# A change to a kernel

A Trainium2 kernel in raw Bass. Each change is traced through the code before it is run; then its result is given, and at the end why.

## The inputs

From the reference program:

~~~python
kernel_name = 'mk_flamingo_gated_d2_seqx_r4_ec4d10'
~~~

The reference program's inputs, by name, type and shape:

~~~text
x: float32 [4, 1024, 256]
ctx_1024: float32 [4, 77, 256]
mask_BxSxS2_bk0: bool [4, 1024, 77]
mask_1x1xSxS2_bk0: bool [1, 1, 1024, 77]
g_xattn: float32 [2]
g_ffn: float32 [2]
L0_xattn_Wq: float32 [256, 256]
L0_xattn_Wk: float32 [256, 256]
L0_xattn_Wv: float32 [256, 256]
L0_ffn_A: float32 [6, 100, 16]
L0_ffn_B: float32 [6, 16, 256]
L0_ffn_w_gate: float32 [256, 6]
L0_ffn_wt_w: float32 [256, 256]
L0_ffn_wt_b: float32 [256]
L0_ffn_wd_w: float32 [256, 256]
L0_ffn_wd_b: float32 [256]
L0_ffn_scale: float32 [1]
L1_xattn_Wv: float32 [16, 16]
L1_xattn_Wk: float32 [16, 16]
L1_xattn_Wq: float32 [16, 16]
L1_xattn_Wo: float32 [256, 256]
L1_xattn_bo: float32 [256]
L1_ffn_g_info: float32 [12, 2, 256]
L1_ffn_W_qkv: float32 [256, 768]
L1_ffn_W_proj: float32 [256, 256]
L1_ffn_b_proj: float32 [256]
~~~

## The kernel

This version passes the check below. Parts that the changes do not touch are left out, as marked.

~~~python
from contextlib import ExitStack
import numpy as np
import concourse.bass as bass
from concourse import mybir
F32 = mybir.dt.float32
BF16 = mybir.dt.bfloat16
U8 = mybir.dt.uint8
ALU = mybir.AluOpType
ACT = mybir.ActivationFunctionType
AX = mybir.AxisListType.X
B, S, C = 4, 1024, 256
KX = 77
# ... lines 13 to 15 left out
P = 128
T = B * S
NT = T // P
NC = T // 512
TB = S // P
UNITS = B * 4
# ... lines 22 to 25 left out
SR = 96
NEG_ROW, POS_ROW, MAX_ROW = 96, 97, 98
def build_program(nc, ins, out):
    ctx = ExitStack()
    with ctx:
        def sb(name, shape, dt=F32):
            return ctx.enter_context(nc.sbuf_tensor(name, shape, dt))
        def sem(name):
            return ctx.enter_context(nc.semaphore(name))
        X = sb("X", [P, NT, C])
# ... lines 36 to 45 left out
        identF = sb("identF", [P, P])
        identB = sb("identB", [P, P], BF16)
        gates = sb("gates", [P, 4])
        small = sb("small", [P, 544])
        ps = ctx.enter_context(nc.psum_tensor("ps", [P, 4096], F32))
        def bank(i, n=1):
            return ps[:, 512 * i:512 * (i + n)]
        W = sb("W", [P, 4608])
        at = [0]
# ... lines 55 to 82 left out
        R2f = R2[:, :]
# ... lines 84 to 169 left out
        SR1 = SR + 4
        K1s = R2f[0:SR1, 0:2464].bitcast(BF16).rearrange("p (h n) -> p h n", h=H)
        V1a = R2f[0:KX, 2464:4512].rearrange("p (b h d) -> p b h d", b=B, h=H)
# ... lines 173 to 178 stand in the diff
        kpart = R5[:, 1232:2156].bitcast(BF16).rearrange("p (a j n) -> p a j n", a=3, j=2)
# ... lines 180 to 182 left out
        Xs = [v.bitcast(BF16).rearrange("p (j n) -> p j n", j=4)
              for v in (R4[0:SR1, 0:2048], R5[0:SR1, 0:2048], R5[0:SR1, 2048:4096])]
# ... lines 185 to 191 stand in the diff
        s_k1 = sem("ctx_keys_product")
# ... lines 193 to 203 left out
        s_pm = sem("part_m")
        s_pl = sem("part_l")
        s_pw = [sem(f"parts_written{n}") for n in range(2)]
        s_xs = [sem(f"x_stack_loaded{n}") for n in range(3)]
        s_mp = sem("max1_product")
# ... lines 209 to 214 stand in the diff
        s_pv = sem("values1_product")
        s_oc = sem("out1_copied")
        s_ot1 = sem("out1_transposed")
# ... lines 218 to 223 left out
        s_wo = sem("projected")
# ... lines 225 to 232 stand in the diff
                TURNS1.append(("half", half_in(m)))
            TURNS1 += [("score", 4 * m + j) for j in range(4)]
        def bank_of(what, n):
            return bank(4 + TURNS1.index((what, n)) % 3)
        QP = nc.dram_tensor("q_parts", (3, B * C, S), BF16).ap()
        KP = nc.dram_tensor("k_parts", (3, B * C, S), BF16).ap()
        MR = nc.dram_tensor("max_rows", (2, 16, P), BF16).ap()
# ... lines 240 to 242 left out
        On2 = R1[:, :].rearrange("p (k u n) -> p k (u n)", u=UNITS, k=TB)
# ... lines 244 to 247 left out
        QST = [v.bitcast(BF16).rearrange("p (j n) -> p j n", j=4) for v in (R2[:, 0:2048], R2[:, 4096:6144])]
        KST = [v.bitcast(BF16).rearrange("p (j n) -> p j n", j=4) for v in (R2[:, 2048:4096], R2[:, 6144:8192])]
# ... lines 250 to 258 left out
        PR = W[:, 0:4096].rearrange("p (u j n) -> p u j n", u=2, j=4)
        XNf = XN[:, :, :, :].rearrange("p u i c -> p (u i c)")
        Oe2 = XNf[:, 0:1024].rearrange("p (u n) -> p u n", u=2)
        mro = XNf[0:16, 1024:1152].bitcast(BF16).rearrange("p (u n) -> p u n", u=2)
# ... lines 263 to 283 left out
        cls = sm2[:, 312:440].rearrange("p (k i) -> p k i", k=4)
        tmp32 = sm2[:, 440:472]
        mm2 = sm2[:, 472:474]
        mmr = sm2[0:2, 474:475]
        mmd = sm2[0:2, 476:478]
        ones2 = sm2[0:2, 480:608]
# ... lines 290 to 298 left out
        MX = sm2[:, 728:760].rearrange("p (u q j) -> p u q j", u=2, q=4)
# ... lines 300 to 326 left out
        s_smt = sem("sim_products_transposed")
# ... lines 328 to 336 stand in the diff
        s_rq = sem("register_scores")
# ... lines 338 to 347 left out
        s_one = sem("max_row_factor_set")
# ... lines 349 to 355 stand in the diff
        s_oe2 = sem("out2_copied")
# ... lines 357 to 362 left out
        SIM_READ, CLS_DONE = 2, 23
# ... lines 364 to 374 stand in the diff
            for a in left[:n]:
                PROLOGUE.append(("tile", a))
                if a == 15:
                    PROLOGUE.append(("rows", 0))
            del left[:n]
        add_tiles(2)
        for b in range(B):
# ... lines 382 to 386 left out
            PROLOGUE.append(("register values", b))
            add_tiles(1)
            PROLOGUE.append(("register sum", b))
# ... lines 390 to 408 stand in the diff
        def _(sp):
# ... lines 410 to 413 left out
            for dst, src in ((ctxT, ins["ctxT"]), (wk0, ins["wk0T"]), (wq0, ins["wq0"]), (wv0, ins["wv0T"])):
                sp.dma_start(dst, src.rearrange("(j p) n -> p j n", p=P)).then_inc(s_w0, 16)
# ... lines 416 to 419 left out
            for i, n in enumerate(("g_xattn", "g_ffn")):
                sp.dma_start(graw[:, 2 * i:2 * i + 2],
                             ins[n].rearrange("(a n) -> a n", a=1).to_broadcast([P, 2])).then_inc(s_g, 16)
# ... lines 423 to 432 left out
            sp.dma_start(fscale, ins["scale"].rearrange("(a n) -> a n", a=1).to_broadcast([P, 1])).then_inc(s_wf, 16)
            sp.dma_start(wo1[:, :, :], ins["wo1T"].rearrange("(j p) n -> p j n", p=P)).then_inc(s_w1, 16)
            sp.dma_start(wproj[:, :, :], ins["wproj"].rearrange("(j p) n -> p j n", p=P)).then_inc(s_w1, 16)
            sp.dma_start(bo1[:, :], ins["bo1"].rearrange("(a n) -> a n", a=1).to_broadcast([P, C])).then_inc(s_w1, 16)
            sp.dma_start(bp2[:, :], ins["bproj"].rearrange("(a n) -> a n", a=1).to_broadcast([P, C])).then_inc(s_w1, 16)
# ... lines 438 to 477 left out
            for c in range(NC):
                rows = slice(C * (c // 2), C * (c // 2) + C)
# ... lines 480 to 511 left out
            def load_max_class_rows(u, j):
                src = CRu.rearrange("k u t -> u k t")[u]
                for t in range(2):
                    v = slice(64 * t + CLS_ROW, 64 * t + MROWS)
                    for g in range(2):
                        sp.dma_start(QMP[j][g][v].rearrange("p (j n) -> p j n", j=2),
                                     src[0:2].unsqueeze(1).to_broadcast([2, 2, S])).then_inc(s_mst[j], 16)
                    sp.dma_start(KM[j][v], src[2:4, 512 * t:512 * t + 512].unsqueeze(1)
                                 .to_broadcast([2, 4, 512])).then_inc(s_mst[j], 16)
# ... lines 521 to 528 left out
            for k in (2, 0, 1, 3):
# ... lines 530 to 534 left out
                if k == 2:
                    sp.wait_ge(s_clw2, 16 * B)
                    sp.dma_start(crow.rearrange("p (b t) -> p b t", b=B),
                                 CR[2, :, 0, :].unsqueeze(0)).then_inc(s_crl, 16)
# ... lines 539 to 573 stand in the diff
                             X[:, 4 * c:4 * c + 4, :]).then_inc(s_out, 16)
            sp.wait_ge(s_out, 16 * NC)
        @block.gpsimd
        def _(pool):
            pool.memset(identF[:, :], 0.0).then_inc(s_const, 1)
# ... lines 579 to 582 left out
            pool.affine_select(out=identF[:, :], in_=identF[:, :], compare_op=ALU.not_equal, fill=1.0,
                               base=0, pattern=[[-1, P]], channel_multiplier=1).then_inc(s_const, 1)
            pool.wait_ge(s_const, 5)
            pool.tensor_copy(identB[:, :], identF[:, :]).then_inc(s_const, 1)
            pool.affine_select(out=blk[:, :], in_=blk[:, :], compare_op=ALU.is_ge, fill=0.0,
                               base=0, pattern=[[-16, 8]], channel_multiplier=1).then_inc(s_const, 1)
            pool.wait_ge(s_const, 7)
            pool.affine_select(out=blk[:, :], in_=blk[:, :], compare_op=ALU.is_ge, fill=0.0,
                               base=15, pattern=[[16, 8]], channel_multiplier=-1).then_inc(s_const, 1)
# ... lines 592 to 606 left out
            pool.wait_ge(s_w1, 16 * 28)
# ... lines 608 to 614 stand in the diff
                        pool.wait_ge(s_pw[n // 2 % 2], 16 * (n // 4))
                    pool.wait_ge(s_pl, n)
                    pool.tensor_copy(PB[:, n // 2 % 2, 1, n % 2], xres[:, n // 2 % 2, n % 2]).then_inc(s_pm, 1)
# ... lines 618 to 623 stand in the diff
                pool.tensor_tensor(xs, xs, bo1[:, :].unsqueeze(1).to_broadcast([P, TB, C]), ALU.add).then_inc(s_xb, 1)
            pool.memset(Rfull, 0.0).then_inc(s_c2, 1)
            pool.memset(regm, 0.0).then_inc(s_c2, 1)
            pool.memset(ones2, 1.0).then_inc(s_c2, 1)
# ... lines 628 to 656 left out
            def stage_values(u, j):
                pool.tensor_copy(VST[j][:, :, :, 0:D].unsqueeze(1),
                                 V2[:, bass.ds(u, 1)].rearrange("p u k (j d) -> p u k j d", j=4)).then_inc(s_vst, 1)
# ... lines 660 to 663 left out
            for j in range(2):
                pool.memset(KST[j][NEG_ROW:MAX_ROW + 1], 1.0).then_inc(s_one, 1)
                pool.wait_ge(s_one, j + 1)
            pool.wait_ge(s_gb2, 1)
            pool.wait_ge(s_xn, 4 * NC)
# ... lines 669 to 678 stand in the diff
            act.activation(gates[:, :], graw, ACT.Tanh).then_inc(s_gt, 1)
            for n, (dst, i, rows, cols) in enumerate(
# ... lines 681 to 683 left out
                act.copy(dst, bank(i)[0:rows, 0:cols]).then_inc(s_ksc, 1)
            for n in range(2):
                act.wait_ge(s_ks, 5 + n)
                act.copy(V0[:, 2 * n:2 * n + 2, :], bank(4 + n)[0:KX, :].rearrange("p (b n) -> p b n", b=2)).then_inc(s_ksc, 1)
# ... lines 688 to 698 left out
            for j in range(2):
                act.wait_ge(s_fs, j + 1)
                act.copy(BWt[:, j, 0:NB16], bank(4 + j)[:, 0:NB16]).then_inc(s_fsc, 1)
            act.wait_ge(s_fs, 3)
            act.copy(BW[0:97, :], bank(6)[0:97, 0:C]).then_inc(s_fsc, 1)
            def y_copy(c):
                act.wait_ge(s_y, c + 1)
                act.copy(yg[:, 512 * c:512 * c + 512], bank(5 + c % 2)[0:NB16 + E, :]).then_inc(s_yc, 1)
# ... lines 707 to 709 left out
            act.copy(k1T, bank(0, 2).rearrange("p (j n) -> p j n", j=2)[:, :, 0:308]).then_inc(s_k1c, 1)
            act.wait_ge(s_k1, 2)
            act.copy(kpart[:, 0], bank(2, 2).rearrange("p (j n) -> p j n", j=2)[:, :, 0:308]).then_inc(s_k1c, 1)
# ... lines 713 to 715 left out
            for c in range(NC):
                v = attn[:, 4 * c:4 * c + 4, :]
                act.wait_ge(s_ad, c + 1)
                act.activation(v, v, ACT.Exp, scale=C ** -0.5).then_inc(s_ae, 1)
            for c in range(NC):
                act.wait_ge(s_at, c + 1)
                act.copy(aT[:, 512 * c:512 * c + 512], bank(6 + c % 2)[0:L, :]).then_inc(s_atc, 1)
# ... lines 723 to 735 left out
            def part_h(n, src):
# ... lines 737 to 740 left out
                act.copy(PB[:, c % 2, 0, n % 2], src).then_inc(s_ph, 1)
            def part_m(n):
                act.wait_ge(s_pr, n + 1)
                act.copy(PB[:, n // 2 % 2, 1, n % 2], xres[:, n // 2 % 2, n % 2]).then_inc(s_pm, 1)
# ... lines 745 to 748 left out
            part_m(FIRST - 1)
            act.wait_ge(s_v1, 1)
            act.wait_ge(s_v1m, 2)
# ... lines 752 to 765 stand in the diff
                if m >= 2:
                    act.wait_ge(s_pv, m - 1)
                for j in range(4):
                    n = 4 * m + j
# ... lines 770 to 777 stand in the diff
                    act.wait_ge(s_wo, c - 1)
                act.copy(OnT[:, c % 2], bank(2 * (c % 2), 2).rearrange("p (j t) -> p j t", j=2)).then_inc(s_onc, 1)
# ... lines 780 to 784 left out
            def copy_sums(c):
# ... lines 786 to 788 left out
                act.copy(sums, bank(0)).then_inc(s_smc, 1)
            for c in range(NC):
# ... lines 791 to 795 left out
                act.copy(Qf[:, c % 2], q).then_inc(s_qf, 1)
# ... lines 797 to 799 left out
                act.copy(PB2[:, 0, 0], Qf[:, c % 2]).then_inc(s_qh, 1)
                act.activation(Qsq[:, c % 2], Qf[:, c % 2], ACT.Square).then_inc(s_qs, 1)
                act.wait_ge(s_qr, c + 1)
                act.copy(PB2[:, 0, 1], res2[:, 0]).then_inc(s_qm, 1)
# ... lines 804 to 806 left out
                act.copy(PB2[:, 1, 0], KT[:, :, 512 * c:512 * c + 512]).then_inc(s_kh, 1)
                act.wait_ge(s_krs, c + 1)
                act.copy(PB2[:, 1, 1], res2[:, 1]).then_inc(s_km, 1)
# ... lines 810 to 814 left out
            for b in range(B):
# ... lines 816 to 818 left out
                act.activation(Pn, bank(4, 2), ACT.Exp, bias=rnm[:, b:b + 1], scale=0.25,
                               accum_out=rden[:, b:b + 1]).then_inc(s_rex, 1)
                act.wait_ge(s_rpt, b + 1)
                if b >= 1:
# ... lines 823 to 857 stand in the diff
                if c >= 2:
                    act.wait_ge(s_wo, n - 1)
                act.copy(OnT2[:, c % 2], bank(2 * (c % 2), 2).rearrange("p (j t) -> p j t", j=2)).then_inc(s_onc, 1)
        @block.tensor
        def _(pe):
# ... lines 863 to 1033 left out
            pe.wait_ge(s_pr, FIRST)
# ... lines 1035 to 1037 left out
            def max_product1(u, qs):
                b, hg = u // 4, u % 4
                pe.wait_ge(s_xs[u % 3], 16 * STACK_DMAS * (u // 3 + 1))
                for q in qs:
# ... lines 1042 to 1046 left out
                    for j in range(4):
                        mm = pe.matmul(o[:, KX * j:KX * j + KX], Xs[u % 3][0:SR, j, P * q:P * q + P],
                                       K1s[0:SR, 4 * hg + j, KX * b:KX * b + KX], start=False, stop=True,
                                       skip_group_check=True)
                    mm.then_inc(s_mp, 1)
# ... lines 1052 to 1061 stand in the diff
                if turn >= 3:
                    before, i = TURNS1[turn - 3]
                    pe.wait_ge(s_e1 if before == "score" else s_pr, i + 1)
                return bank_of(what, n)
            def scores1(m):
# ... lines 1067 to 1070 left out
                pe.wait_ge(s_mrc, m + 1)
                for j in range(4):
# ... lines 1073 to 1078 left out
                    pe.matmul(o, I4[:, 0:KX], mb1[:, t], start=False, stop=True).then_inc(s_sc, 1)
            def values1(m):
                u = m // 2
                pe.wait_ge(s_e1, 4 * m + 4)
                if m >= 1:
                    pe.wait_ge(s_oc, m)
# ... lines 1085 to 1087 left out
                mm.then_inc(s_pv, 1)
            def out_transposes1(m):
                pe.wait_ge(s_oc, m + 1)
# ... lines 1091 to 1094 left out
                mm.then_inc(s_ot1, 1)
            for q in range(2):
                max_product1(0, range(4 * q, 4 * q + 4))
                max_transposes1(q)
            keep_warm(4, 16)
            for m in range(2 * UNITS):
# ... lines 1101 to 1110 stand in the diff
            def transposes1(c):
# ... lines 1112 to 1118 left out
            pe.wait_ge(s_on, 2 * UNITS)
# ... lines 1120 to 1190 left out
            sim_transposes(NC - 2)
# ... lines 1192 to 1202 stand in the diff
                if b >= 1:
# ... lines 1204 to 1227 left out
            def register_sum(b):
# ... lines 1229 to 1257 stand in the diff
                    mm = pe.matmul(bank(7)[32 * h:32 * h + 32, :], VST[j][:, k, h, :], PR[:, s % 2, h, :],
                                   start=(k == 0), stop=(k == TB - 1))
# ... lines 1260 to 1283 stand in the diff
                for n, s in enumerate(ORDER):
                    us, js = (u, j) if s >= SHIFT else (u + 1, jn)
                    if s < SHIFT and last:
                        break
                    if s == 8:
                        pe.wait_ge(s_row[1], 16 * (u + 1))
# ... lines 1290 to 1311 stand in the diff
            for what, arg in PROLOGUE:
                if what == "register scores":
                    register_scores(arg)
                elif what == "register transposes":
                    register_transposes(arg)
                elif what == "register values":
                    register_values(arg)
                elif what == "register sum":
                    register_sum(arg)
                else:
# ... lines 1322 to 1331 stand in the diff
            pe.wait_ge(s_row[0], 16)
            pe.wait_ge(s_rgn, B)
# ... lines 1334 to 1348 stand in the diff
                if c >= 2:
# ... lines 1350 to 1371 left out
        def _(dve):
# ... lines 1373 to 1385 left out
            def ln_chunks(k, chunks, then):
                for c in chunks:
                    dve.wait_ge(s_rs, 2 * (B * k + c // 2) + 2)
                    if NC * k + c >= 2:
                        before = (0, NC, 2 * NC, 4 * NC)[k]
                        dve.wait_ge(s_tr, before + (2 * (c - 1) if k == 2 and c >= 2 else c - 1))
                    if k == 1 and c >= 2:
                        dve.wait_ge(s_xg, c - 1)
                    for i in range(4):
                        ins_ = dve.tensor_scalar(ln_chunk_buf(c)[:, i, :], X[:, 4 * c + i, :],
                                                 mv[:, 4 * c + i, 0:1], rstd[:, 4 * c + i:4 * c + i + 1],
                                                 ALU.subtract, ALU.mult)
                    ins_.then_inc(s_xn, 1)
                    then(c)
# ... lines 1400 to 1535 left out
            dve.tensor_copy(I4.rearrange("p (j n) -> p j n", j=4),
                            identB[0:KX, 0:KX].unsqueeze(1).to_broadcast([KX, 4, KX])).then_inc(s_mk1, 1)
# ... lines 1538 to 1549 left out
            def maxima1(m, between=lambda: None):
# ... lines 1551 to 1557 left out
                dve.tensor_scalar(Mn[:, u % 2, v], M1[:, u % 2, v], -1.0, None, ALU.mult).then_inc(s_mn, 1)
            def normalise1(m):
                u, q = m // 2, m % 2
                b, hg = u // 4, u % 4
                O = bank(3).rearrange("p (q j d) -> p q j d", q=4, j=4)
                dve.wait_ge(s_ot1, m + 1)
                if m >= 1:
                    dve.wait_ge(s_on, m)
                dve.reciprocal(rc1, O[:, :, :, D]).then_inc(s_rc, 1)
                dve.wait_ge(s_rc, m + 1)
# ... lines 1568 to 1592 stand in the diff
                for c in (2 * b, 2 * b + 1):
# ... lines 1594 to 1606 left out
            dve.tensor_copy(BBm.rearrange("p (g d) -> p g d", g=8),
                            blk[:, :].unsqueeze(2).to_broadcast([P, 8, 16])).then_inc(s_qc, 1)
# ... lines 1609 to 1661 left out
            link(dve.tensor_reduce(simr, dt2.rearrange("p (i h) -> p i h", h=H), AX, ALU.add))
            link(dve.tensor_scalar(simc, simr, 1.0 / H, None, ALU.mult))
            link(dve.scalar_tensor_tensor(tmp32, regm, -BIG, simc, ALU.mult, ALU.add))
            link(dve.tensor_reduce(mm2[:, 0:1], tmp32, AX, ALU.max))
# ... lines 1666 to 1675 stand in the diff
            link(dve.tensor_scalar(simc, simc, mmb[:, 1:2], rrg, ALU.add, ALU.mult))
# ... lines 1677 to 1679 left out
            link(dve.tensor_tensor(cls[:, 1, :], tmp32, regm, ALU.add))
# ... lines 1681 to 1687 stand in the diff
            dve.wait_ge(s_qrr, B + 1)
            for j in range(2):
                dve.tensor_tensor(Qbd[:, :, j, 0:8 * REG].rearrange("p b (g r) -> p b g r", g=8),
                                  QR[:, j].unsqueeze(2).to_broadcast([P, B, 8, REG]),
                                  blk[:, :].unsqueeze(1).unsqueeze(3).to_broadcast([P, B, 8, REG]),
                                  ALU.mult).then_inc(s_qrr, 1)
            dve.tensor_reduce(rmask, Rfull, AX, ALU.add).then_inc(s_c2, 1)
            dve.tensor_reduce(Rsel, Rfull.rearrange("p g r -> p r g"), AX, ALU.add).then_inc(s_c2, 1)
            dve.wait_ge(s_c2, 8 + B)
            def register_maximum(b):
                dve.wait_ge(s_rq, b + 1)
                dve.tensor_reduce(rmx[:, b:b + 1], bank(4, 2), AX, ALU.max).then_inc(s_rm, 1)
# ... lines 1700 to 1714 left out
            def register_kept(b):
                dve.wait_ge(s_rsm, b + 1)
# ... lines 1717 to 1740 stand in the diff
                    register_maximum(arg)
                elif what == "register values":
                    register_masked(arg)
# ... lines 1744 to 1775 stand in the diff
            for c in range(NC):
# ... lines 1777 to 1826 left out
~~~

## The check

Each version is built for the chip and then run in the instruction-level simulator with its race detector on. The run must end, and the outputs must be finite and agree with the reference within bounds. A version can fail by a data race, a semaphore race, a deadlock, NaN or inf, wrong values, a read of memory that it has not written, or a refusal by the build. The simulator fills memory that was never written with NaN and refuses most reads of bytes that still belong to an earlier tile. The race detector takes semaphore waits and drains, with what follows from them, as order. Queue order serves between TensorE's matmuls and transposes, except in the row-tile case below; on another engine it does not order a compute instruction's write after an earlier compute instruction's read, whatever the distance. It also counts as data races, when nothing orders them, two engines on one PSUM bank and 32-partition quadrant, reads included; two matmuls from different row tiles of one tiling mode into one bank and quadrant; and two Pool instructions in which different Q7 cores both read or both write the same 16 partitions, the cores being counted from each operand's start partition. A wait on an engine's compute instruction covers its earlier compute instructions. Most reads of SBUF or PSUM bytes last written under another tensor's name are refused, padding included.

## Change 1, to the kernel above

~~~diff
--- before.py
+++ after.py
@@ -173,6 +173,7 @@
         mb1 = R2f[0:KX, 4512:5024].bitcast(BF16)
         M1u = R2f[0:KX, 5024:5280].bitcast(U8)
         I4 = R2f[0:KX, 5280:5434].bitcast(BF16)
+        mrow1 = R2f[SR:SR1, 5434:5946].bitcast(BF16).rearrange("p (u n) -> p u n", u=2)
         Oe = R2f[:, 6100:7124].rearrange("p (u n) -> p u n", u=2)
         k1T = R5[:, 0:616].rearrange("p (j n) -> p j n", j=2)
         kr1 = R5[:, 616:1232].rearrange("p (j n) -> p j n", j=2)
@@ -185,7 +186,7 @@
         On = R1[:, :].rearrange("p (i c) -> p i c", i=NT)
         OnT = R3f[:, 0:2048].rearrange("p (u j n) -> p u j n", u=2, j=2)
         M1 = small[:, 400:464].rearrange("p (u q j) -> p u q j", u=2, q=8)
-        Mn = small[:, 464:528].rearrange("p (u q j) -> p u q j", u=2, q=8)
+        Mn = small[:, 464:496].bitcast(BF16).rearrange("p (u q j) -> p u q j", u=2, q=8)
         rc1 = small[:, 528:544].rearrange("p (q j) -> p q j", q=4)
         s_w1 = sem("layer1_weights_loaded")
         s_bd = sem("block_diagonals_made")
@@ -209,6 +210,7 @@
         s_mr = sem("max1_reduced")
         s_mn = sem("max1_negated")
         s_mt = sem("max1_transposed")
+        s_mrs = sem("max1_rows_staged")
         s_mrc = sem("max1_rows")
         s_sc = sem("scores1")
         s_e1 = sem("probs1")
@@ -225,8 +227,10 @@
         s_x3 = sem("x3_added")
         STACK_DMAS = 6
         FIRST = 4
+        HALVES = {max(0, 8 * (i // 4) - 2) + i % 4: FIRST + i for i in range(12)}
+        CHUNKS = {0: 3, 4: 4, 6: 5, 12: 6, 14: 7}
         def half_in(m):
-            return FIRST + 4 * (m // 8) + m % 8 if m % 8 < 4 and m // 8 + 1 < B else None
+            return HALVES.get(m)
         TURNS1 = []
         for m in range(2 * UNITS):
             if half_in(m) is not None:
@@ -328,9 +332,7 @@
         s_smk = sem("sim_products_kept")
         s_sc2 = sem("sim_chain")
         s_rp = sem("norms_made")
-        s_mmt = sem("extremes_transposed")
-        s_mmb = sem("extremes_broadcast")
-        s_clt = sem("classes_transposed")
+        s_cp = sem("class_products")
         s_clw = sem("class_rows_written")
         s_clw2 = sem("register_key_row_written")
         s_crl = sem("register_key_row_loaded")
@@ -349,7 +351,8 @@
         s_mrw = [sem(f"max_rows_in_dram{n}") for n in range(2)]
         s_row = [sem(f"max_rows_loaded{n}") for n in range(2)]
         s_turn = sem("turn_filled")
-        s_tfree = sem("turn_free")
+        s_tfree = sem("pair_free")
+        s_bfree = sem("small_turn_free")
         s_sco = sem("scores2")
         s_sfree = sem("score_bank_free")
         s_pv2 = sem("values2_product")
@@ -364,11 +367,6 @@
         STACK2_DMAS = 14
         QM_ORDER, KM_ORDER, CLS_ROW, MROWS = (0, 0, 1), (0, 1, 0), 48, 50
         MSTACK_DMAS = (12 + 3 * 2 + 4 + 2)
-        SCORE_BANKS = [n % 3 for n in range(63)] + [1]
-        def score_bank(n):
-            return bank(4 + SCORE_BANKS[n])
-        def bank_turn(n):
-            return next(d for d in range(1, 8) if SCORE_BANKS[n - d] == SCORE_BANKS[n])
         LEAD = 6
         PROLOGUE, left = [("register scores", 0)], list(range(32 - LEAD))
         def add_tiles(n):
@@ -390,19 +388,35 @@
             add_tiles(1)
         assert not left
         SHIFT = 2
-        SPLIT = False
         ORDER = [(n + SHIFT) % 16 for n in range(16)]
-        PLAN = [[("tile", n)] for n in range(32)] + [[("out", 1)]]
-        PLAN[1].append(("rows", 1))
-        PLAN[19].append(("rows", 0))
-        PLAN[18].append(("out", 0))
+        PLAN = [[("tile", n)] for n in range(32)]
+        PLAN[2].insert(0, ("rows", 1))
+        PLAN[18].insert(0, ("rows", 0))
+        PLAN[20].insert(0, ("out", 0))
+        PLAN[30].insert(0, ("out", 1))
         PLAN_LAST = [[] for _ in range(32)] + [[("out", 1)]]
-        PLAN_LAST[1].append(("rows", 1))
-        PLAN_LAST[18].append(("out", 0))
-        TURNS0 = 33
+        PLAN_LAST[2].append(("rows", 1))
+        PLAN_LAST[20].append(("out", 0))
+        PAIRS0 = 33
         TURNS = sum(len(x) for x in PLAN)
-        flat, flat_last = sum(PLAN, []), sum(PLAN_LAST, [])
-        ROWS1, ROWS0, ROWS1_LAST = flat.index(("rows", 1)), flat.index(("rows", 0)), flat_last.index(("rows", 1))
+        SMALL = [("rows", 1), ("rows", 0), ("out", 0), ("out", 1)]
+        SMALL_LAST = [("rows", 1), ("out", 0), ("out", 1)]
+        def small_turn(u, what, arg):
+            return 4 * u + (SMALL_LAST if u + 1 == UNITS else SMALL).index((what, arg))
+        USERS = [("score", n) for n in range(4 * SHIFT)]
+        for u in range(UNITS):
+            last = u + 1 == UNITS
+            for n, s in enumerate(ORDER):
+                if s >= SHIFT or not last:
+                    v = u if s >= SHIFT else u + 1
+                    USERS += [("score", 64 * v + 4 * s + h) for h in range(4)]
+                for what, arg in (PLAN_LAST if last else PLAN)[2 * n] + (PLAN_LAST if last else PLAN)[2 * n + 1]:
+                    if what != "tile":
+                        USERS.append(("small", small_turn(u, what, arg)))
+        USERS.append(("small", small_turn(UNITS - 1, "out", 1)))
+        PLACE = {x: i for i, x in enumerate(USERS)}
+        def third_bank(what, n):
+            return bank(4 + PLACE[what, n] % 3)
         def ln_chunk_buf(c):
             return XN[:, c % 2]
         @block.sync
@@ -539,35 +553,31 @@
             sp.wait_ge(s_clw, 16 * 3 * B)
             load_max_class_rows(0, 0)
             load_max_stacks(1, 1)
-            def store_row(j, half, filled, stored):
-                sp.wait_ge(s_tfree, filled)
+            def store_row(j, half, filled, n, stored):
+                sp.wait_ge(filled, n)
                 sp.dma_start(MR[half], mro[:, half, :]).then_inc(s_mrw[half], 16)
                 sp.wait_ge(s_mrw[half], 16 * stored + 16)
                 sp.dma_start(QST[j][MAX_ROW:MAX_ROW + 1, :, 512 * half:512 * half + 512],
                              MR[half].rearrange("(h q) n -> h (q n)", h=4).unsqueeze(0)).then_inc(s_row[half], 16)
             sp.wait_ge(s_rq, B)
             load_parts(0, 0)
-            store_row(0, 0, 2 + 17, 0)
+            store_row(0, 0, s_tfree, 17, 0)
             sp.wait_ge(s_one, 1)
             load_class_rows(0, 0)
             load_parts(1, 1)
             sp.wait_ge(s_one, 2)
             load_class_rows(1, 1)
             def body_sp(u, j, last=False, load=True):
-                base = 2 + TURNS0 + TURNS * u + 1
-                store_row(j, 1, base + (ROWS1_LAST if last else ROWS1), u)
+                store_row(j, 1, s_bfree, small_turn(u, "rows", 1) + 1, u)
                 if load:
                     load_max_stacks(u + 2, j)
                 if not last:
-                    store_row(1 - j, 0, base + ROWS0, u + 1)
+                    store_row(1 - j, 0, s_bfree, small_turn(u, "rows", 0) + 1, u + 1)
                 if load:
                     sp.wait_ge(s_sco, 64 * (u + 1))
                     load_stacks(u + 2, j)
-            with sp.Fori(0, 7) as i:
-                for j in range(2):
-                    body_sp(2 * i + j, j)
-            body_sp(14, 0, load=False)
-            body_sp(15, 1, last=True, load=False)
+            for u in range(UNITS):
+                body_sp(u, u % 2, last=u + 1 == UNITS, load=u + 2 < UNITS)
             for c in range(NC):
                 sp.wait_ge(s_x3, NC + c + 1)
                 sp.dma_start(out[c // 2].rearrange("(i p) c -> p i c", p=P)[:, 4 * (c % 2):4 * (c % 2) + 4, :],
@@ -608,7 +618,7 @@
             pool.wait_ge(s_gt, 1)
             pool.tensor_scalar(bo1[:, :], bo1[:, :], gates[:, 1:2], None, ALU.mult).then_inc(s_gb, 1)
             pool.wait_ge(s_gb, 1)
-            for n in range(2 * NC):
+            def part_l(n):
                 if n >= FIRST:
                     pool.wait_ge(s_pr, n + 1)
                     if n // 2 >= 2:
@@ -618,6 +628,23 @@
                 pool.wait_ge(s_pm, n + 1)
                 pool.tensor_tensor(PB[:, n // 2 % 2, 2, n % 2], xres[:, n // 2 % 2, n % 2],
                                    PB[:, n // 2 % 2, 1, n % 2], ALU.subtract).then_inc(s_pl, 1)
+                pool.wait_ge(s_pl, n + 1)
+            def max_rows1(m):
+                pool.wait_ge(s_mrs, m + 1)
+                if m >= 6:
+                    pool.wait_ge(s_sc, 4 * (m - 5))
+                pool.tensor_copy(Xs[m // 2 % 3][SR:SR1, :, 512 * (m % 2):512 * (m % 2) + 512],
+                                 mrow1[:, m % 2].unsqueeze(1).to_broadcast([4, 4, 512])).then_inc(s_mrc, 1)
+                pool.wait_ge(s_mrc, m + 1)
+            for n in range(FIRST):
+                part_l(n)
+            max_rows1(0)
+            max_rows1(1)
+            for m in range(2 * UNITS):
+                if half_in(m) is not None:
+                    part_l(half_in(m))
+                if m + 2 < 2 * UNITS:
+                    max_rows1(m + 2)
             for b in range(B):
                 pool.wait_ge(s_xn, NC * 2 + 2 * b + 2)
                 xs = X[:, TB * b:TB * b + TB, :]
@@ -669,10 +696,9 @@
             for b in range(B):
                 xs = X[:, TB * b:TB * b + TB, :]
                 pool.tensor_tensor(xs, xs, bp2[:, :].unsqueeze(1).to_broadcast([P, TB, C]), ALU.add).then_inc(s_xb2, 1)
-            with pool.Fori(0, 7) as i:
-                for j in range(2):
-                    pool.wait_ge(s_pv2, 2 + 16 * (2 * i + j + 1))
-                    stage_values(2 * i + j + 2, j)
+            for u in range(UNITS - 2):
+                pool.wait_ge(s_pv2, 2 + 16 * (u + 1))
+                stage_values(u + 2, u % 2)
         @block.scalar
         def _(act):
             act.wait_ge(s_g, 32)
@@ -752,14 +778,18 @@
             for j in range(2):
                 act.copy(V1a[:, :, 8 * j:8 * j + 8, 0:D],
                          bank(4 + j)[0:KX, :].rearrange("p (b h d) -> p b h d", b=B, h=8)).then_inc(s_v1c, 1)
-            def max_rows1(m):
+            def stage_rows1(m):
                 act.wait_ge(s_mt, m + 1)
-                if m >= 6:
-                    act.wait_ge(s_sc, 4 * (m - 5))
-                act.copy(Xs[m // 2 % 3][SR:SR1, :, 512 * (m % 2):512 * (m % 2) + 512],
-                         bank(2)[SR:SR1, :].unsqueeze(1).to_broadcast([4, 4, 512])).then_inc(s_mrc, 1)
-            max_rows1(0)
-            max_rows1(1)
+                if m >= 2:
+                    act.wait_ge(s_mrc, m - 1)
+                act.copy(mrow1[:, m % 2], bank(2)[SR:SR1, :]).then_inc(s_mrs, 1)
+            def copy_out1(m):
+                act.wait_ge(s_pv, m + 1)
+                if m >= 2:
+                    act.wait_ge(s_ot1, m - 1)
+                act.copy(Oe[:, m % 2], bank(7)).then_inc(s_oc, 1)
+            stage_rows1(0)
+            stage_rows1(1)
             for m in range(2 * UNITS):
                 if half_in(m) is not None:
                     part_h(half_in(m), bank_of("half", half_in(m)))
@@ -770,8 +800,11 @@
                     act.wait_ge(s_sc, n + 1)
                     act.activation(P1[:, m % 2, j, :], bank_of("score", n)[0:KX, :], ACT.Exp,
                                    scale=0.25).then_inc(s_e1, 1)
+                if m >= 1:
+                    copy_out1(m - 1)
                 if m + 2 < 2 * UNITS:
-                    max_rows1(m + 2)
+                    stage_rows1(m + 2)
+            copy_out1(2 * UNITS - 1)
             for c in range(NC):
                 act.wait_ge(s_onT, c + 1)
                 if c >= 2:
@@ -823,35 +856,34 @@
                     act.wait_ge(s_rv, b)
                 act.copy(PnT, bank(6, 2).rearrange("p (k n) -> p k n", k=TB)).then_inc(s_rpc, 1)
             act.wait_ge(s_rv, B)
-            def exps(u, s):
+            def exps(u, s, between=lambda: None):
                 act.wait_ge(s_pv2, 16 * u + s + 1)
                 for h in range(4):
                     n = 4 * s + h
+                    if h == 3:
+                        between()
                     act.wait_ge(s_sco, 64 * u + n + 1)
-                    act.activation(PR[:, s % 2, h, :], score_bank(n), ACT.Exp,
+                    act.activation(PR[:, s % 2, h, :], third_bank("score", 64 * u + n), ACT.Exp,
                                    scale=0.25).then_inc(s_sfree, 1)
             def copy_out2(u, half):
                 act.wait_ge(s_pv2, 16 * u + 8 * half + 10)
                 act.copy(Oe2[:, half, :], bank(7)).then_inc(s_oe2, 1)
             def body_act(u, last=False):
                 for s in ORDER:
+                    def between():
+                        if s in (0, 8):
+                            copy_out2(u, int(s == 0))
                     if s >= SHIFT:
-                        exps(u, s)
+                        exps(u, s, between)
                     elif not last:
-                        exps(u + 1, s)
-                    if s == 8:
-                        copy_out2(u, 0)
-                    if s == 0:
-                        copy_out2(u, 1)
-            act.sem_inc(s_sfree, 4)
+                        exps(u + 1, s, between)
+                    else:
+                        between()
             act.sem_inc(s_oe2, 1)
             for s in range(SHIFT):
                 exps(0, s)
-            with act.Fori(0, 7) as i:
-                for j in range(2):
-                    body_act(2 * i + j)
-            body_act(14)
-            body_act(15, last=True)
+            for u in range(UNITS):
+                body_act(u, last=u + 1 == UNITS)
             for c in range(NC):
                 n = NC + c
                 act.wait_ge(s_onT, n + 1)
@@ -1052,10 +1084,10 @@
             def max_transposes1(m):
                 pe.wait_ge(s_mn, m + 1)
                 if m >= 1:
-                    pe.wait_ge(s_mrc, m)
+                    pe.wait_ge(s_mrs, m)
                 for i in range(4):
                     mm = pe.matmul(bank(2)[SR:SR1, P * i:P * i + P], Mn[:, m // 2 % 2, 4 * (m % 2) + i, :],
-                                   identF[:, :], start=True, stop=True)
+                                   identB[:, :], start=True, stop=True)
                 mm.then_inc(s_mt, 1)
             def take_bank(what, n):
                 turn = TURNS1.index((what, n))
@@ -1101,10 +1133,10 @@
                 scores1(m)
                 if m >= 1:
                     values1(m - 1)
+                if m + 2 < 2 * UNITS:
+                    max_transposes1(m + 2)
                 if m >= 2:
                     out_transposes1(m - 2)
-                if m + 2 < 2 * UNITS:
-                    max_transposes1(m + 2)
             values1(2 * UNITS - 1)
             out_transposes1(2 * UNITS - 2)
             out_transposes1(2 * UNITS - 1)
@@ -1192,11 +1224,11 @@
             sim_products(NC - 1)
             sim_transposes(NC - 1)
             pe.wait_ge(s_sc2, 9)
-            pe.transpose(bank(2)[0:2, 0:P], mm2, identF[:, :]).then_inc(s_mmt, 1)
+            pe.transpose(bank(2)[0:2, 0:P], mm2, identF[:, :]).then_inc(s_cp, 1)
             pe.wait_ge(s_sc2, 11)
-            pe.matmul(bank(3)[:, 0:2], ones2, mmd, start=True, stop=True).then_inc(s_mmb, 1)
+            pe.matmul(bank(3)[:, 0:2], ones2, mmd, start=True, stop=True).then_inc(s_cp, 1)
             pe.wait_ge(s_sc2, CLS_DONE - 1)
-            pe.transpose(bank(2)[:, 0:P], cls.rearrange("p k i -> p (k i)"), identF[:, :]).then_inc(s_clt, 1)
+            pe.transpose(bank(2)[:, 0:P], cls.rearrange("p k i -> p (k i)"), identF[:, :]).then_inc(s_cp, 1)
             pe.wait_ge(s_sc2, CLS_DONE)
             pe.wait_ge(s_crl, 16)
             def register_scores(b):
@@ -1229,29 +1261,34 @@
                 pe.wait_ge(s_rk, 2 * b + 2)
                 pe.matmul(bank(7)[0:REG, 0:C], Rsel, omk.rearrange("p j n -> p (j n)"),
                           start=True, stop=True).then_inc(s_rsm, 1)
-            def take_turn(n, k):
-                pe.wait_ge(s_tfree, n + 1)
-                return bank(2 * (k % 2), 2)
-            def max_tile(n, k, a, j):
-                pl = take_turn(n, k)
+            def take_pair(p):
+                if p >= 2:
+                    pe.wait_ge(s_tfree, p - 1)
+                return bank(2 * ((p + 1) % 2), 2)
+            def take_third(what, n):
+                place = PLACE[what, n]
+                if place >= 3:
+                    before, i = USERS[place - 3]
+                    pe.wait_ge(s_sfree if before == "score" else s_bfree, i + 1)
+                return third_bank(what, n)
+            def max_tile(p, a, j):
+                pl = take_pair(p)
                 q, h = a // 4, a % 4
                 for i in range(2):
                     v = slice(64 * i, 64 * i + MROWS)
                     mm = pe.matmul(pl[:, 512 * i:512 * i + 512], QMH[j][h][v, P * q:P * q + P], KM[j][v, h, :],
                                    start=True, stop=True)
                 mm.then_inc(s_turn, 1)
-            def max_rows(n, k, half):
-                pl = take_turn(n, k)
-                pe.transpose(pl[0:16, 0:P], MX[:, half].rearrange("p j q -> p (j q)"), identF[:, :]).then_inc(s_turn, 1)
-            def out_turn(n, k, half, seen):
-                pl = take_turn(n, k)
+            def max_rows(o, half):
+                pe.transpose(o[0:16, 0:P], MX[:, half].rearrange("p j q -> p (j q)"), identF[:, :]).then_inc(s_turn, 1)
+            def out_turn(o, half, seen):
                 pe.wait_ge(s_oe2, seen)
                 for i in range(4):
-                    mm = pe.transpose(pl[:, P * i:P * i + P], Oe2[:, half, P * i:P * i + P], identF[:, :])
+                    mm = pe.transpose(o[:, P * i:P * i + P], Oe2[:, half, P * i:P * i + P], identF[:, :])
                 mm.then_inc(s_turn, 1)
             def values2(u, s, j):
                 half, k = s // 8, s % 8
-                pe.wait_ge(s_sfree, 4 + 64 * u + 4 * s + 4)
+                pe.wait_ge(s_sfree, 64 * u + 4 * s + 4)
                 if k == 0:
                     pe.wait_ge(s_oe2, 2 * u + half + 1)
                 for h in range(4):
@@ -1260,24 +1297,26 @@
                 mm.then_inc(s_pv2, 1)
             def scores2(u, s, h, j):
                 n = 4 * s + h
-                pe.wait_ge(s_sfree, 64 * u + n + 5 - bank_turn(n))
-                pe.matmul(score_bank(n), KST[j][0:MAX_ROW + 1, h, P * (s % 8):P * (s % 8) + P],
-                          QST[j][0:MAX_ROW + 1, h, 512 * (s // 8):512 * (s // 8) + 512],
-                          start=True, stop=True).then_inc(s_sco, 1)
+                o = take_third("score", 64 * u + n)
+                for c in range(4):
+                    t = P * (s % 8) + 32 * c
+                    mm = pe.matmul(o[32 * c:32 * c + 32, :], KST[j][0:MAX_ROW + 1, h, t:t + 32],
+                                   QST[j][0:MAX_ROW + 1, h, 512 * (s // 8):512 * (s // 8) + 512],
+                                   start=True, stop=True)
+                mm.then_inc(s_sco, 1)
             def body_pe(u, j, loads, last=False):
-                base = TURNS0 + TURNS * u
                 jn = 1 - j
-                k = 0
-                def turns(entries, k):
+                p = PAIRS0 + 32 * u
+                def turns(entries):
                     for what, arg in entries:
                         if what == "tile":
-                            max_tile(base + k, k, arg, jn)
+                            max_tile(p + arg, arg, jn)
                         elif what == "rows":
-                            max_rows(base + k, k, arg)
+                            o = take_third("small", small_turn(u, what, arg))
+                            pe.wait_ge(s_tfree, p + 16 * (1 - arg))
+                            max_rows(o, arg)
                         else:
-                            out_turn(base + k, k, arg, 2 * u + 2 + arg)
-                        k += 1
-                    return k
+                            out_turn(take_third("small", small_turn(u, what, arg)), arg, 2 * u + 2 + arg)
                 if not last:
                     pe.wait_ge(s_mst[jn], 16 * MSTACK_DMAS * loads)
                 plan = PLAN_LAST if last else PLAN
@@ -1290,22 +1329,20 @@
                     if s == 0:
                         pe.wait_ge(s_stk[jn], 16 * STACK2_DMAS * loads)
                         pe.wait_ge(s_row[0], 16 * (u + 2))
-                    for h in range(4):
+                    for h in range(3):
                         scores2(us, s, h, js)
-                    k = turns(plan[2 * n], k)
-                    if not SPLIT:
-                        k = turns(plan[2 * n + 1], k)
                     if s == 0:
                         values2(u, 15, j)
                     else:
                         if s == 1:
                             pe.wait_ge(s_vst, u + 2)
                         values2(us, s - 1, js)
-                    if SPLIT:
-                        k = turns(plan[2 * n + 1], k)
+                    scores2(us, s, 3, js)
+                    turns(plan[2 * n])
+                    turns(plan[2 * n + 1])
                 if last:
                     values2(u, 15, j)
-                turns(plan[32], k)
+                    turns(plan[32])
             pe.sem_inc(s_pv2, 2)
             pe.wait_ge(s_qrr, B + 3)
             n = 0
@@ -1322,10 +1359,11 @@
                     if n == 0:
                         pe.wait_ge(s_mst[0], 16 * MSTACK_DMAS)
                     if what == "tile":
-                        max_tile(n, n + 1, arg, 0)
+                        max_tile(n, arg, 0)
                     else:
-                        pe.wait_ge(s_tfree, n + 2)
-                        max_rows(n, n + 1, arg)
+                        o = take_pair(n)
+                        pe.wait_ge(s_tfree, n)
+                        max_rows(o, arg)
                     n += 1
             pe.wait_ge(s_one, 2)
             pe.wait_ge(s_stk[0], 16 * STACK2_DMAS)
@@ -1334,15 +1372,12 @@
             for i in range(4 * SHIFT):
                 scores2(0, i // 4, i % 4, 0)
                 if i < LEAD:
-                    max_tile(n + i, n + i + 1, 32 - LEAD + i, 0)
+                    max_tile(n + i, 32 - LEAD + i, 0)
             pe.wait_ge(s_vst, 1)
             for s in range(SHIFT - 1):
                 values2(0, s, 0)
-            with pe.Fori(0, 7) as i:
-                for j in range(2):
-                    body_pe(2 * i + j, j, i + 1 + j)
-            body_pe(14, 0, 8)
-            body_pe(15, 1, 0, last=True)
+            for u in range(UNITS):
+                body_pe(u, u % 2, (u + 1) // 2 + 1, last=u + 1 == UNITS)
             pe.wait_ge(s_avg, 1)
             def transposes2(c):
                 n = NC + c
@@ -1568,25 +1603,16 @@
                 dst = On[:, TB * b + 4 * q:TB * b + 4 * q + 4, 64 * hg:64 * hg + 64]
                 dve.tensor_tensor(dst.rearrange("p q (j d) -> p q j d", j=4), O[:, :, :, 0:D],
                                   rc1.unsqueeze(3).to_broadcast([P, 4, 4, D]), ALU.mult).then_inc(s_on, 1)
-            def copy_out1(m):
-                dve.wait_ge(s_pv, m + 1)
-                if m >= 2:
-                    dve.wait_ge(s_ot1, m - 1)
-                dve.tensor_copy(Oe[:, m % 2], bank(7)).then_inc(s_oc, 1)
             maxima1(0)
             maxima1(1)
             for m in range(2 * UNITS):
                 n = half_in(m)
                 if m + 2 < 2 * UNITS:
                     maxima1(m + 2, lambda: residue(n, bank_of("half", n)) if n is not None else None)
-                if m >= 1:
-                    copy_out1(m - 1)
-                c = 2 * (m // 8) + {0: 3, 6: 4}.get(m % 8, NC)
-                if c < NC:
-                    ln_chunks(2, [c], lambda c: None)
+                if m in CHUNKS:
+                    ln_chunks(2, [CHUNKS[m]], lambda c: None)
                 if m >= 2:
                     normalise1(m - 2)
-            copy_out1(2 * UNITS - 1)
             normalise1(2 * UNITS - 2)
             normalise1(2 * UNITS - 1)
             def x3_batch(b):
@@ -1666,10 +1692,10 @@
             link(dve.scalar_tensor_tensor(tmp32, regm, BIG, simc, ALU.mult, ALU.add))
             link(dve.tensor_reduce(mm2[:, 1:2], tmp32, AX, ALU.min))
             link(dve.tensor_scalar(mm2[:, 1:2], mm2[:, 1:2], -1.0, None, ALU.mult))
-            dve.wait_ge(s_mmt, 1)
+            dve.wait_ge(s_cp, 1)
             link(dve.tensor_reduce(mmr, bank(2)[0:2, 0:P], AX, ALU.max))
             link(dve.tensor_scalar(mmd, identF[0:2, 0:2], mmr, None, ALU.mult))
-            dve.wait_ge(s_mmb, 1)
+            dve.wait_ge(s_cp, 2)
             link(dve.tensor_copy(mmb, bank(3)[:, 0:2]))
             link(dve.tensor_tensor(rng, mmb[:, 0:1], mmb[:, 1:2], ALU.add))
             link(dve.reciprocal(rrg, rng))
@@ -1681,7 +1707,7 @@
             link(dve.tensor_scalar(cls[:, 0, :], cls[:, 1, :], -1.0, 1.0, ALU.mult, ALU.add))
             link(dve.tensor_scalar(cls[:, 2, :], tmp32, -BIG, None, ALU.mult))
             link(dve.tensor_scalar(cls[:, 3, :], cls[:, 0, :], -BIG, None, ALU.mult))
-            dve.wait_ge(s_clt, 1)
+            dve.wait_ge(s_cp, 3)
             link(dve.tensor_copy(clsT, bank(2)[:, 0:P]))
             assert ch[0] == CLS_DONE
             dve.memset(W[:, 2048:2816], 0.0).then_inc(s_qrr, 1)
@@ -1717,24 +1743,23 @@
                 dve.tensor_scalar(regn[:, b, :], bank(7)[0:REG, 0:C], 0.5, None, ALU.mult).then_inc(s_rgn, 1)
             def turn_wait(n):
                 dve.wait_ge(s_turn, n + 1)
-            def reduce_tile(n, k, a):
+            def reduce_tile(n, p, a):
                 half, q, h = a // 16, a // 4 % 4, a % 4
                 turn_wait(n)
-                dve.tensor_reduce(MX[:, half, h, q:q + 1], bank(2 * (k % 2), 2), AX, ALU.max).then_inc(s_tfree, 1)
-            def rows_turn(n, k, half):
+                dve.tensor_reduce(MX[:, half, h, q:q + 1], bank(2 * ((p + 1) % 2), 2), AX, ALU.max).then_inc(s_tfree, 1)
+            def rows_turn(n, o, half, free):
                 turn_wait(n)
-                dve.tensor_scalar(mro[:, half, :], bank(2 * (k % 2))[0:16, 0:P], -1.0, None,
-                                  ALU.mult).then_inc(s_tfree, 1)
-            def normalise2(n, k, u, half):
-                O = bank(2 * (k % 2)).rearrange("p (q j d) -> p q j d", q=4, j=4)
-                dve.wait_ge(s_tfree, 2 + n)
+                dve.tensor_scalar(mro[:, half, :], o[0:16, 0:P], -1.0, None, ALU.mult).then_inc(free, 1)
+            def normalise2(n, o, u, half):
+                O = o.rearrange("p (q j d) -> p q j d", q=4, j=4)
+                if small_turn(u, "out", half):
+                    dve.wait_ge(s_bfree, small_turn(u, "out", half))
                 turn_wait(n)
                 dve.reciprocal(rc2, O[:, :, :, D]).then_inc(s_rc2, 1)
                 dve.wait_ge(s_rc2, 2 * u + half + 1 + B)
-                dst = On2[:, 4 * half:4 * half + 4, bass.ds(64 * u, 64)].rearrange("p q (j d) -> p q j d", j=4)
+                dst = On2[:, 4 * half:4 * half + 4, 64 * u:64 * u + 64].rearrange("p q (j d) -> p q j d", j=4)
                 dve.tensor_tensor(dst, O[:, :, :, 0:D], rc2.unsqueeze(3).to_broadcast([P, 4, 4, D]),
-                                  ALU.mult).then_inc(s_tfree, 1)
-            dve.sem_inc(s_tfree, 2)
+                                  ALU.mult).then_inc(s_bfree, 1)
             n = 0
             for what, arg in PROLOGUE:
                 if what == "register scores":
@@ -1744,32 +1769,29 @@
                 elif what == "register sum":
                     register_kept(arg)
                 elif what == "tile":
-                    reduce_tile(n, n + 1, arg)
+                    reduce_tile(n, n, arg)
                     n += 1
                 elif what == "rows":
                     dve.wait_ge(s_rq, B)
-                    rows_turn(n, n + 1, arg)
+                    rows_turn(n, bank(2 * ((n + 1) % 2)), arg, s_tfree)
                     n += 1
             for i in range(LEAD):
-                reduce_tile(n + i, n + i + 1, 32 - LEAD + i)
+                reduce_tile(n + i, n + i, 32 - LEAD + i)
             def body_dve(u, last=False):
-                base = TURNS0 + TURNS * u
-                k = 0
-                for step in (PLAN_LAST if last else PLAN):
-                    for what, arg in step:
-                        if what == "tile":
-                            reduce_tile(base + k, k, arg)
-                        elif what == "rows":
-                            rows_turn(base + k, k, arg)
+                n = PAIRS0 + TURNS * u
+                for what, arg in sum(PLAN_LAST if last else PLAN, []):
+                    if what == "tile":
+                        reduce_tile(n, PAIRS0 + 32 * u + arg, arg)
+                    else:
+                        o = third_bank("small", small_turn(u, what, arg))
+                        if what == "rows":
+                            rows_turn(n, o, arg, s_bfree)
                         else:
-                            normalise2(base + k, k, u, arg)
-                        k += 1
-            with dve.Fori(0, 7) as i:
-                for j in range(2):
-                    body_dve(2 * i + j)
-            body_dve(14)
-            body_dve(15, last=True)
-            dve.wait_ge(s_tfree, 2 + TURNS0 + TURNS * 15 + 3)
+                            normalise2(n, o, u, arg)
+                    n += 1
+            for u in range(UNITS):
+                body_dve(u, last=u + 1 == UNITS)
+            dve.wait_ge(s_bfree, small_turn(UNITS - 1, "out", 1) + 1)
             dve.scalar_tensor_tensor(On2[0:REG, 0, :], On2[0:REG, 0, :], 0.5,
                                      regn.rearrange("p b c -> p (b c)"), ALU.mult,
                                      ALU.add).then_inc(s_avg, 1)
~~~

### Trace

1. The hunks in order.
 - mrow1 is new at R2f[96:100, 5434:5946]; Mn becomes bf16.
 - s_mrs is new; HALVES and CHUNKS reschedule layer 1.
 - s_cp replaces three semaphores; s_bfree is new.
 - score_bank gives way to USERS/PLACE, with banks 4 to 6 shared by scores and small turns.
 - SP waits on s_bfree for rows, and its loop is unrolled.
 - Pool gains max_rows1 between part_l calls.
 - ACT gains stage_rows1 and copy_out1, and copy_out2 moves before the fourth exp.
 - PE: identB in the max transposes, their order against the out transposes, take_pair/take_third, four 32-column score matmuls, score 3 after values2.
 - DVE loses copy_out1 and gets new banks and counts.

2. mrow1 space. 512 fp32 words give 1024 bf16, so [4, 2, 512]. I4 ends at 5434 and Oe starts at 6100, so both are clear. Views in lines left out could lie there. ACT writes mrow1 from bank(2)[96:100], and Pool reads it from SBUF. Pool never touches PSUM, which the Trainium skill forbids it.

3. Mn. 32 words hold 64 bf16, which matches 2·8·4. lhsT [128,4] and identB are both bf16, the output is [4,128] fp32 at partition 96. The old path rounded the same -max to bf16 when copying into Xs, so the values agree. The slot rewrite at m+4 follows s_mp of later PE products.

4. Can mrow1 or bank 2 be overwritten too soon? `act.wait_ge(s_mrc, m - 1)` at m=2 needs Pool copy 0; at m=31 it needs copies 0..29. `pe.wait_ge(s_mrs, m)` holds bank 2 until staging m-1. Xs slot m//2%3 returns at m+6: m=6 waits s_sc 4, scores1(0) done; m=31 waits 104, scores1(25). These close.

5. Do Pool's cores clash, one operand starting at 96 (core 0) against 128-partition PB work (core 6)? part_l ends with `pool.wait_ge(s_pl, n + 1)` and max_rows1 with `pool.wait_ge(s_mrc, m + 1)`. The bo1 scaling before is followed by s_gb. Every neighbour is separated.

6. Xs[1] and Xs[2] lie over kpart in R5. The Pool write at m=2 follows s_mrs 3, hence s_mt 3, s_mn 3 and the max product, which waits s_xs[1]. The old ACT write had the same chain.

7. Layer 1 cycle at middle m. ACT: exps(m), copy_out1(m-1) needing s_pv m, then stage m+2. PE: scores1(m), values1(m-1), max_transposes1(m+2), out_transposes1(m-2). values1(m-1) needs s_e1 4m and s_oc m-1, both earlier. The transposes need s_mn m+3 from the start of DVE trip m and s_mrs m+2 from ACT trip m-1. DVE normalise1(m-2) needs s_ot1 m-1, reached after s_mn is given. Pool max_rows1(m+2) serves scores1(m+2). At the end copy_out1(31) needs s_ot1 30, given in PE trip 31. No cycle.

8. Does bank 3 lose an order because copy_out1 left DVE? The old copy_out1(m-2) was issued in DVE trip m-1 before normalise1(m-3), so s_oc never covered that read; the order lies in lines left out (s_on), untouched. Oe's rewrite waits s_ot1 m-1. Bank 7 waits s_oc m.

9. HALVES: m=0..3 gives 4..7, 6..9 gives 8..11, 14..17 gives 12..15. Chunk 4 is normalised at m=4 for half 8 at m=6; chunk 5 at m=6 for half 10 at m=8; chunk 6 at 12 for 14; chunk 7 at 14 for 16. XN reuse: c=5 wants s_tr 16+8, halves 0..7, issued by m=3; c=7 wants halves 0..11, issued by m=9. Batch 2 is needed near m=14, batch 3 near 22. SP's part stores are left out; the halves come no later than before.

10. USERS order against issue order. PE takes scores 0,1,2,3 of a step, then plan[2n] and plan[2n+1]; USERS lists the same. SMALL is rows 1 (n=1), rows 0 (n=9), out 0 (n=10), out 1 (n=15), indices 4u..4u+3; the last unit gives 60, 61, 62. DVE increments s_bfree in that order, ACT s_sfree by rising 64u+n. Each taker waits for the reader three places back, so no bank holds two users.

11. The removed initial sem_incs carried order too. First scores write banks 4 to 6 with no third-bank wait. ACT's register exps and PnT copies precede the register values that read PnT, and PE waits `s_rgn, B`. Pair 0 goes to banks 2-3 after s_sc2 CLS_DONE; pair 1 to banks 0-1, behind the same chain. Some feeding waits are left out, and the order of those reads rests on them.

12. Can copy_out2 at h=3 deadlock? At s=8 it needs s_pv2 16u+10, values 0..7. PE issues values2(u,7) after score h=2 and before h=3; that product needs step 7's exps, done. At s=0 it needs 16u+18; values2(u,15) sits likewise. On the last unit `between()` runs alone, with 258 = 2+256 met by the trailing values2. out 1 at n=15 follows the copy at n=14.

13. Pairs. p waits s_tfree p-1, pair p-2 reduced. Prologue rows is pair 16, waits 16 and SP waits 17. Body rows 1 waits 33+32u, all former tiles; rows 0 waits p+16 with tiles 0..17 issued. DVE's s_turn base 33+36u matches 36 entries. The bank formula ((p+1)%2) is equal on both engines. MX rewrites follow a later s_turn.

14. mro and MR reuse: PE waits s_row[1] at s=8 and s_row[0] at s=0 before the next rows turn, whose DVE result SP awaits. rc2 waits s_bfree small_turn, covering the previous multiply.

15. Score matmuls: K=99, 32 columns, outputs at 0/32/64/96, so column tiles of one row tile. The Trainium skill ties the output's start partition to the column tile. The last one's increment suffices, since it says matmuls complete in program order. Max tiles with K=50 at rows 0 and 64 remain in banks 0 to 3.

16. Unrolled counts: (u+1)//2+1 gives 1,2,2,3,...,8 at u=14, equal to the old i+1+j. stage_values(u+2) waits 2+16(u+1). s_cp goes 1, 2, 3 from PE alone.

17. The riskiest new access is Pool's write of Xs[96:100], closed by s_mrs, `s_sc 4*(m-5)` and the s_mrc wait behind it; next the shared banks, closed by take_third. No fault was found; the forecast is that the check passes, the residue being lines left out.

Verdict before the run: it passes the check (chance of passing: 83 in 100).

### Result

The version passed the check.

## Why change 1 passed

A near version failed with a data race:

~~~text
RaceCondition: Serialization hazard (Pool instruction with Q7 core 0 reading SBUF partitions 96-111 then Pool instruction with Q7 core 6 reading SBUF partitions 96-111): the earlier instruction is Pool instruction #52 and engine Pool is only synchronized with Pool instructions through #51 when the current instruction issues; two Q7 cores both reading, or both writing, the same 16 SBUF partitions at the same time can corrupt data and hang the Pool engine (seen on trn2 hardware). Make the Pool engine wait for the earlier instruction's completion before it issues the current one.
Earlier instruction:
[cut]
~~~

From that version to this one:

~~~diff
--- before.py
+++ after.py
@@ -629,4 +629,5 @@
                 pool.tensor_tensor(PB[:, n // 2 % 2, 2, n % 2], xres[:, n // 2 % 2, n % 2],
                                    PB[:, n // 2 % 2, 1, n % 2], ALU.subtract).then_inc(s_pl, 1)
+                pool.wait_ge(s_pl, n + 1)
             def max_rows1(m):
                 pool.wait_ge(s_mrs, m + 1)
@@ -635,4 +636,5 @@
                 pool.tensor_copy(Xs[m // 2 % 3][SR:SR1, :, 512 * (m % 2):512 * (m % 2) + 512],
                                  mrow1[:, m % 2].unsqueeze(1).to_broadcast([4, 4, 512])).then_inc(s_mrc, 1)
+                pool.wait_ge(s_mrc, m + 1)
             for n in range(FIRST):
                 part_l(n)
~~~

The easiest place to break is the Pool queue, where `max_rows1` now sits between `part_l` calls. The `tensor_copy` in `max_rows1` works on operands that start at partition 96 (`mrow1`, and `Xs[...][SR:SR1]`), so core 0 serves partitions 96-111. The `PB` and `xres` work in `part_l` starts at partition 0, so core 6 serves them.

The deciding rule comes from the check and the message: two cores that both read, or both write, the same 16 partitions need a wait between the instructions. The Trainium skill adds that consecutive Pool instructions are no barrier between cores.

The near version lacked both added waits. Its message has core 0 reading first and core 6 second, with instruction #52 not waited for. That is `max_rows1` followed by a `part_l`, likely `max_rows1(1)` before `part_l(4)`, since `part_l(4)` waits on `s_pr` and `s_pl` but not on `s_mrc`. `pool.wait_ge(s_mrc, m + 1)` closes it. `pool.wait_ge(s_pl, n + 1)` closes the reverse order, core 6 then core 0; no run shows that order failing (not run).

The change introduced this hazard: the earlier kernel copied those rows on ACT.

The trace in hindsight. The forecast was right. Step 5 decided it: it named core 0 against core 6, quoted both waits and covered both directions. Steps 2, 8, 9 and 11 leaned on left-out lines: other views in R2, the `s_on` order around bank 3, the part stores, and the waits that feed the first users of the score banks. The pass settles those doubts for the simulator only, and settles nothing about the chip.

To carry over. When a copy of a few rows that starts at a high partition moves onto Pool among full 128-partition instructions, count the cores from each operand's start partition and look for a completion wait on both sides of it.
